# A change to a kernel

A Trainium2 kernel in Tile for eight cores. Each change is traced through the code before it is run; then its result is given, and at the end why.

## The inputs

From the reference program:

~~~python
kernel_name = 'mk_adj_preln_d2_adj_r2_f254b9'
~~~

The reference program's inputs, by name, type and shape, before any split over the cores:

~~~text
x: bfloat16 [2048, 256]
adj: bfloat16 [2048, 2048]
L0_gnn_W1: bfloat16 [256, 64]
L0_gnn_W2: bfloat16 [64, 64]
L0_gnn_W3: bfloat16 [256, 64]
L0_gnn_U1: bfloat16 [2, 256, 256]
L0_gnn_U2: bfloat16 [2, 256, 256]
L0_gnn_U3: bfloat16 [2, 256, 256]
L0_gnn_gamma: bfloat16 [256]
L0_gnn_beta: bfloat16 [256]
L1_gnn_W_sa: bfloat16 [256, 256]
L1_gnn_a_sa: bfloat16 [1, 512]
L1_gnn_W_gcnb: bfloat16 [256, 256]
L1_gnn_b_gcnb: bfloat16 [256]
L1_gnn_Wa: bfloat16 [1, 512]
L1_gnn_ba: bfloat16 [1]
L1_gnn_Wb: bfloat16 [1, 512]
L1_gnn_bb: bfloat16 [1]
~~~

## The kernel

This version passes the check below.

~~~python
from concourse import mybir
import concourse.bass as bass
from concourse.masks import make_identity
AF = mybir.ActivationFunctionType
OP = mybir.AluOpType
ET = mybir.EngineType
BF = mybir.dt.bfloat16
F32 = mybir.dt.float32
I16 = mybir.dt.int16
GROUPS = [list(range(8))]
CODE_LO = 14209
STEPS = [1024 >> k for k in range(11)]
BIG = 30000.0
def input_shard_spec():
    return {"x": (("core_a", "core_b", "hbm"), None)}
def kernel(tc, ins, outs):
    nc = tc.nc
    pid = nc.partition_id()
    with tc.sbuf_pool(name="sb", bufs=1) as sb, tc.psum_pool(name="ps", bufs=1) as ps:
        with tc.manual_schedule(engines={ET.PE, ET.DVE, ET.Activation, ET.Pool, ET.SP}):
            body(tc, nc, ins, outs[0], pid, sb, ps)
def body(tc, nc, ins, out, pid, sb, ps):
    V, A, P, T = nc.vector, nc.scalar, nc.gpsimd, nc.tensor
    cnt = [0]
    def st(shape, dt, name, tag=None):
        cnt[0] += 1
        nm = "%s_%d" % (name, cnt[0])
        return sb.tile(shape, dt, name=nm, tag=tag or nm)
    def pt(shape, dt, name, bank):
        cnt[0] += 1
        return ps.tile(shape, dt, name="%s_%d" % (name, cnt[0]), offset=2048 * bank)
    def gather(pairs, patterns):
        ctx = tc.collective(replica_groups=GROUPS, shared_outs=[o[:] for o, _ in pairs], sems=len(pairs))
        cc = ctx.__enter__()
        left = [len(pairs)]
        sends = []
        def mk(k):
            def f():
                o, s = pairs[k]
                inc = cc.remote_dma_broadcast_einops(o[:], s, remote_sem=cc.sems[k], repeat=patterns[k])
                cc.wait_inc(cc.sems[k], inc, acquire=[o[:]])
                left[0] -= 1
                if left[0] == 0:
                    ctx.__exit__(None, None, None)
            return f
        return [mk(k) for k in range(len(pairs))]
    xo = st([128, 2, 256], BF, "xo")
    nc.sync.dma_start(out=xo[:], in_=ins["x"].rearrange("(t p) d -> p t d", p=128))
    def loadw(key, k, n, eng, idx=None, dst=None):
        t = dst if dst is not None else st([128, k // 128, n], BF, key)[:]
        s = ins[key] if idx is None else ins[key][idx]
        eng.dma_start(out=t, in_=s.rearrange("(c p) n -> p c n", p=128))
        return t
    w1 = loadw("L0_gnn_W1", 256, 64, A)
    w2 = st([64, 64], BF, "w2")
    A.dma_start(out=w2[:], in_=ins["L0_gnn_W2"][:, :])
    w3 = loadw("L0_gnn_W3", 256, 64, A)
    adjT = st([128, 16, 256], BF, "adjT")
    adjr = [st([128, 2048], BF, "adjr", tag="ta%d" % i) for i in range(2)]
    for i in range(2):
        nc.sync.dma_start(out=adjr[i][:], in_=ins["adj"][bass.ds(pid * 256 + i * 128, 128), :])
    ident = st([128, 128], BF, "ident")
    make_identity(nc, ident[:])
    mhalf = st([128, 2], F32, "mhalf")
    P.memset(mhalf[:], -0.5)
    hall = st([128, 8, 2, 258], BF, "hall")
    kall1 = st([64, 8, 256], BF, "kall1")
    hx = st([128, 2, 258], BF, "hx")
    km1 = st([64, 256], BF, "km1")
    send_k1, send_h = gather([(kall1, km1[:]), (hall, hx[:])], ["R p f -> S p R f", "R p t f -> S p R t f"])
    V.memset(hx[:, :, 256:257], 1.0)
    V.memset(hx[:, :, 257:258], 0.0)
    ones = st([128, 128], BF, "ones")
    V.memset(ones[:], 1.0)
    eshift = st([128, 2, 256], BF, "eshift")
    V.memset(eshift[:], 0.0)
    w1T = st([64, 256], BF, "w1T")
    pp = pt([64, 256], BF, "w1Tp", 6)
    for c in range(2):
        T.transpose(pp[:, c * 128:(c + 1) * 128], w1[:, c, :], ident[:])
    A.copy(w1T[:], pp[:])
    w12 = st([128, 2, 64], BF, "w12")
    pp = pt([128, 2, 64], F32, "w12p", 7)
    for c in range(2):
        T.matmul(pp[:, c, :], w1T[:, c * 128:(c + 1) * 128], w2[:], start=True, stop=True)
    A.copy(w12[:], pp[:])
    def stats(src, name, i, mv):
        bs = st([128, 6], F32, name + "bs")
        V.bn_stats(out=bs[:], in_=src)
        V.bn_aggr(out=mv[:, i, :], in_=bs[:])
    def rstd(mv, sl, name, n, eps=1e-5):
        rs = st([128, n], F32, name + "rs")
        ve = st([128, n], F32, name + "ve")
        V.tensor_scalar(out=ve[:], in0=mv[:, sl, 1], scalar1=eps, scalar2=None, op0=OP.add)
        P.tensor_tensor(out=rs[:], in0=ve[:], in1=mhalf[:, 0:n], op=OP.pow)
        return rs
    mv0 = st([128, 2, 2], F32, "mv0")
    for i in range(2):
        stats(xo[:, i, :], "ln0", i, mv0)
    rs = rstd(mv0, slice(0, 2), "ln0", 2)
    nident = st([128, 128], BF, "nident")
    V.tensor_scalar(out=nident[:], in0=ident[:], scalar1=-1.0, scalar2=None, op0=OP.mult)
    for i in range(2):
        V.tensor_copy(eshift[:, i, i * 128:(i + 1) * 128], ident[:])
    xm = st([128, 2, 256], F32, "xm")
    for i in range(2):
        V.tensor_scalar(out=xm[:, i, :], in0=xo[:, i, :], scalar1=mv0[:, i, 0:1], scalar2=mv0[:, i, 0:1], op0=OP.max, op1=OP.subtract)
    for i in range(2):
        V.tensor_scalar(out=hx[:, i, 0:256], in0=xm[:, i, :], scalar1=rs[:, i:i + 1], scalar2=None, op0=OP.mult)
    adp = {}
    def adj_tr(i, hf, c0, c1):
        if c0 == 0:
            adp[i, hf] = pt([128, 8, 128], BF, "adp", 4 + 2 * i + hf)
        pp = adp[i, hf]
        for c in range(c0, c1):
            T.transpose(pp[:, c, :], adjr[i][:, (hf * 8 + c) * 128:(hf * 8 + c + 1) * 128], ident[:])
    def adj_ev(i, hf):
        dst = adjT[:, hf * 8:(hf + 1) * 8, i * 128:(i + 1) * 128]
        if hf == 0:
            A.copy(dst, adp[i, hf][:])
        else:
            V.tensor_copy(dst, adp[i, hf][:])
    adj_tr(0, 0, 0, 2)
    hT = st([128, 2, 256], BF, "hT")
    for i in range(2):
        isl = slice(i * 128, (i + 1) * 128)
        pp = pt([128, 2, 128], BF, "hTp", 2 + i)
        for c in range(2):
            T.transpose(pp[:, c, :], hx[:, i, c * 128:(c + 1) * 128], ident[:])
        if i == 0:
            A.copy(hT[:, :, isl], pp[:])
        else:
            V.tensor_copy(hT[:, :, isl], pp[:])
    adj_tr(0, 0, 2, 6)
    def qk(srcT, km, name, bk, bq):
        kp = pt([64, 256], F32, name + "kp", bk)
        for c in range(2):
            T.matmul(kp[:], w3[:, c, :], srcT[:, c, :], start=(c == 0), stop=(c == 1))
        qp = pt([64, 256], F32, name + "qp", bq)
        for c in range(2):
            T.matmul(qp[:], w12[:, c, :], srcT[:, c, :], start=(c == 0), stop=(c == 1))
        A.copy(km[:], kp[:])
        qT = st([64, 256], BF, name + "qT")
        V.tensor_copy(qT[:], qp[:])
        return qT
    qT = qk(hT, km1, "s1", 0, 1)
    send_k1()
    send_h()
    adj_tr(0, 0, 6, 8)
    adj_ev(0, 0)
    for i, hf in [(0, 1), (1, 0), (1, 1)]:
        adj_tr(i, hf, 0, 8)
        adj_ev(i, hf)
    maskb = st([128, 16, 256], BF, "maskb")
    def hc(c, lo=0, hi=257):
        return hall[:, c // 2, c % 2, lo:hi]
    adjc = st([128, 16, 256], BF, "adjc")
    V.memset(adjc[:, 0, 0:1], 0.0)
    S = nc.sync
    S.dma_start(out=adjc[:], in_=ins["adj"][:, bass.ds(pid * 256, 256)].rearrange("(c p) d -> p c d", p=128))
    wsa = loadw("L1_gnn_W_sa", 256, 256, S)
    acol = st([128, 2, 2], BF, "acol")
    for n in range(2):
        S.dma_start(out=acol[:, :, n:n + 1], in_=ins["L1_gnn_a_sa"][:, n * 256:(n + 1) * 256].rearrange("a (c p) -> p c a", p=128))
    u3 = st([128, 2, 512], BF, "u3")
    for s in range(2):
        loadw("L0_gnn_U3", 256, 256, S, s, u3[:, :, s * 256:(s + 1) * 256])
    u1 = [loadw("L0_gnn_U1", 256, 256, S, s) for s in range(2)]
    u2 = [loadw("L0_gnn_U2", 256, 256, S, s) for s in range(2)]
    bet = st([128, 256], BF, "bet")
    S.dma_start(out=bet[:], in_=ins["L0_gnn_beta"][:].partition_broadcast(128))
    gam = st([128, 256], BF, "gam")
    S.dma_start(out=gam[:], in_=ins["L0_gnn_gamma"][:].partition_broadcast(128))
    wgb = st([128, 2, 258], BF, "wgb")
    S.dma_start(out=wgb[:, :, 0:256], in_=ins["L1_gnn_W_gcnb"].rearrange("(c p) n -> p c n", p=128))
    wright = st([128, 2, 2], BF, "wright")
    for n, key in enumerate(["L1_gnn_Wa", "L1_gnn_Wb"]):
        S.dma_start(out=wgb[:, :, 256 + n:257 + n], in_=ins[key][:, 0:256].rearrange("a (c p) -> p c a", p=128))
        S.dma_start(out=wright[:, :, n:n + 1], in_=ins[key][:, 256:512].rearrange("a (c p) -> p c a", p=128))
    brow = st([1, 256], BF, "brow")
    S.dma_start(out=brow[:], in_=ins["L1_gnn_b_gcnb"][None, :])
    bab = st([128, 2], BF, "bab")
    S.dma_start(out=bab[:, 0:1], in_=ins["L1_gnn_ba"][:].partition_broadcast(128))
    S.dma_start(out=bab[:, 1:2], in_=ins["L1_gnn_bb"][:].partition_broadcast(128))
    tail_b = [st([128, 2048], BF, "tb") for _ in range(2)]
    tail_a = [st([128, 1024], BF, "tA") for i in range(2)]
    jrk = [st([128, 1408], BF, "jr") for _ in range(2)]
    class Search:
        def __init__(s, qT, kall, name, NA, side, before=None):
            s.name, s.NA, s.side = name, NA, side
            s.es, s.C9, s.t, s.cd, s.R, s.acc = [None] * 2, [None] * 2, [None] * 2, [None] * 2, [None] * 2, [None] * 2
            nm = [None] * 2
            big = [None] * 2
            for i in range(2):
                big[i] = pt([128, 2048], F32, name + "big", 4 * i)
                mx = st([128, 2], F32, name + "mx")
                for h in range(2):
                    for q in (2 * h, 2 * h + 1):
                        T.matmul(big[i][:, q * 512:(q + 1) * 512], qT[:, i * 128:(i + 1) * 128], kall[:, 2 * q:2 * q + 2, :], start=True, stop=True)
                    V.reduce_max(out=mx[:, h:h + 1], in_=big[i][:, h * 1024:(h + 1) * 1024], axis=mybir.AxisListType.X)
                nm[i] = st([128, 1], F32, name + "nm")
                V.tensor_scalar(out=nm[i][:], in0=mx[:, 0:1], scalar1=mx[:, 1:2], scalar2=-1.0, op0=OP.max, op1=OP.mult)
                if i == 0 and before is not None:
                    before()
                s.t[i] = st([128, 2], I16, name + "t")
                P.memset(s.t[i][:, 0:1], CODE_LO + STEPS[0])
                P.memset(s.t[i][:, 1:2], CODE_LO + STEPS[0] - 32768)
            for i in range(2):
                s.es[i] = st([128, 2048], BF, name + "e", tag="e%d" % i)
                z = st([128, 1], F32, name + "z")
                A.activation(s.es[i][:], big[i][:], AF.Exp, bias=nm[i][:], accum_out=z[:])
                s.C9[i] = st([128, 1], F32, name + "C")
                P.tensor_scalar(out=s.C9[i][:], in0=z[:], scalar1=0.9, scalar2=None, op0=OP.mult)
            s.half(0, 0)
        def half(s, n, i, other=None):
            t, e = s.t[i], s.es[i]
            NA = s.NA
            tp, tn = t[:, 0:1].bitcast(BF), t[:, 1:2].bitcast(BF)
            w = STEPS[n]
            s.R[i] = None
            if NA:
                s.R[i] = st([128, 1], F32, s.name + "R")
                A.activation(jrk[i][:, 0:NA], e[:, 0:NA], AF.Relu, bias=tn, accum_out=s.R[i][:])
                V.tensor_scalar(out=tail_b[i][:, 0:NA], in0=e[:, 0:NA], scalar1=tp, scalar2=tp, op0=OP.is_ge, op1=OP.mult)
            s.cd[i] = st([128, 2], I16, s.name + "cd")
            P.tensor_scalar(out=s.cd[i][:], in0=t[:], scalar1=(-1.0 if w == 1 else -w / 2.0), scalar2=None, op0=OP.add)
            if other is not None:
                s.fin(other, 1 - i)
            V.tensor_scalar(out=tail_a[i][:, 0:2048 - NA], in0=e[:, NA:], scalar1=tp, scalar2=None, op0=OP.max)
            V.tensor_scalar(out=tail_b[i][:, NA:], in0=e[:, NA:], scalar1=tp, scalar2=tp, op0=OP.is_lt, op1=OP.mult)
            acc = pt([128, 128], F32, s.name + "acc", 4 * i)
            s.acc[i] = acc
            nd, na = 16 - NA // 128, NA // 128
            for c in range(na):
                T.matmul(acc[:], ident[:], tail_b[i][:, c * 128:(c + 1) * 128], start=(c == 0), stop=False)
            for c in range(nd):
                T.matmul(acc[:], ident[:], tail_a[i][:, c * 128:(c + 1) * 128], start=(na == 0 and c == 0), stop=False)
            for c in range(na, 16):
                T.matmul(acc[:], nident[:], tail_b[i][:, c * 128:(c + 1) * 128], start=False, stop=(c == 15))
            if s.side:
                s.side.pop(0)()
        def fin(s, n, i):
            w = STEPS[n]
            F = st([128, 1], F32, s.name + "F")
            V.reduce_sum(out=F[:], in_=s.acc[i][:], axis=mybir.AxisListType.X)
            thr = s.C9[i]
            if s.R[i] is not None:
                thr = st([128, 1], F32, s.name + "thr")
                P.tensor_tensor(out=thr[:], in0=s.C9[i][:], in1=s.R[i][:], op=OP.subtract)
            u = st([128, 1], F32, s.name + "u")
            P.tensor_scalar(out=u[:], in0=F[:], scalar1=thr[:], scalar2=float(w), op0=OP.is_ge, op1=OP.mult)
            tn = st([128, 2], I16, s.name + "t")
            P.tensor_scalar(out=tn[:], in0=s.cd[i][:], scalar1=u[:], scalar2=None, op0=OP.add)
            s.t[i] = tn
        def run(s):
            N = len(STEPS)
            s.half(0, 1, 0)
            for n in range(1, N):
                s.half(n, 0, n - 1)
                s.half(n, 1, n)
            s.mask(0, N - 1)
            s.mask(1)
            while s.side:
                s.side.pop(0)()
        def mask(s, i, other=None):
            am = s.am[i] = st([128, 2048], BF, s.name + "am", tag="ta%d" % i)
            def ge(lo, hi):
                V.tensor_scalar(out=tail_b[i][:, lo:hi], in0=s.es[i][:, lo:hi], scalar1=s.t[i][:, 0:1].bitcast(BF), scalar2=None, op0=OP.is_ge)
            pieces = PIECES[i]
            ge(*pieces[0])
            for k, (lo, hi) in enumerate(pieces):
                if i == 1 and k + 1 < len(pieces):
                    ge(*pieces[k + 1])
                if i == 0 and k:
                    ge(lo, hi)
                V.tensor_tensor(out=am[:, lo:hi], in0=tail_b[i][:, lo:hi], in1=s.es[i][:, lo:hi], op=OP.mult)
                if k == 0 and other is not None:
                    s.fin(other, 1 - i)
        am = [None, None]
        def apply(s, rhs, fill, post):
            amT = st([128, 16, 256], BF, s.name + "amT", tag="amT")
            accs = [pt([128, 257], F32, s.name + "xap", 4 * i + 3) for i in range(2)]
            def tr(i, k):
                lo, hi = PIECES[i][k]
                n = (hi - lo) // 128
                pp = pt([128, n, 128], BF, s.name + "tp", (1, 2)[k] if i == 0 else (5, 6, 4)[k])
                for c in range(n):
                    T.transpose(pp[:, c, :], s.am[i][:, lo + c * 128:lo + (c + 1) * 128], ident[:])
                dst = amT[:, lo // 128:hi // 128, i * 128:(i + 1) * 128]
                if i == 1 and k > 0:
                    V.tensor_copy(dst, pp[:])
                else:
                    A.copy(dst, pp[:])
            def mm(i, k):
                lo, hi = PIECES[i][k]
                for c in range(lo // 128, hi // 128):
                    T.matmul(accs[i][:], amT[:, c, i * 128:(i + 1) * 128], rhs(c), start=(c == 0), stop=(c == 15))
            fill()
            tr(0, 0)
            tr(0, 1)
            mm(0, 0)
            tr(1, 0)
            tr(1, 1)
            tr(1, 2)
            mm(0, 1)
            for k in range(3):
                mm(1, k)
            post(accs)
    PIECES = [[(0, 1024), (1024, 2048)], [(0, 1024), (1024, 1536), (1536, 2048)]]
    y1 = st([128, 2, 256], BF, "y1")
    rc = st([128, 2, 2], F32, "rc")
    wm = st([128, 2, 512], BF, "wm")
    wall = st([128, 8, 2, 512], BF, "wall", tag="wall")
    y1T = st([128, 2, 256], BF, "y1T")
    D = {}
    def y_mm(i, g):
        def f():
            if g == 0:
                D[i] = pt([128, 257], F32, "yp", 2 + 4 * i)
            for c in range(g * 3, 16 if g == 4 else g * 3 + 3):
                T.matmul(D[i][:], adjT[:, c, i * 128:(i + 1) * 128], hc(c), start=(c == 0), stop=(c == 15))
        return f
    def cs_mm(i):
        def f():
            D["c", i] = pt([128, 1], F32, "csp", 3 + 4 * i)
            for c in range(16):
                T.matmul(D["c", i][:], adjc[:, c, i * 128:(i + 1) * 128], ones[:, 0:1], start=(c == 0), stop=(c == 15))
        return f
    def y_fin(i):
        def f():
            s = st([128, 2], F32, "rcs")
            V.tensor_scalar(out=s[:, 0:1], in0=D[i][:, 256:257], scalar1=1.0, scalar2=1e-12, op0=OP.add, op1=OP.max)
            V.tensor_scalar(out=s[:, 1:2], in0=D["c", i][:], scalar1=1.0, scalar2=1e-12, op0=OP.add, op1=OP.max)
            V.reciprocal(rc[:, i, :], s[:])
            V.tensor_tensor(out=y1[:, i, :], in0=D[i][:, 0:256], in1=hx[:, i, 0:256], op=OP.add)
            for k in range(2):
                V.tensor_scalar(out=wm[:, i, k * 256:(k + 1) * 256], in0=y1[:, i, :], scalar1=rc[:, i, k:k + 1], scalar2=None, op0=OP.mult)
        return f
    def w_x():
        gather([(wall, wm[:])], ["R p t f -> S p R t f"])[0]()
    def y1t(c):
        def f():
            pp = pt([128, 256], BF, "y1tp", 2 + 4 * c)
            for i in range(2):
                T.transpose(pp[:, i * 128:(i + 1) * 128], y1[:, i, c * 128:(c + 1) * 128], ident[:])
            A.copy(y1T[:, c, :], pp[:])
        return f
    vcol = st([128, 2, 1], BF, "vcol")
    vrep = st([128, 2, 128], BF, "vrep")
    wsaT = st([128, 2, 256], BF, "wsaT")
    arep = st([128, 2, 128], BF, "arep")
    vrb = st([128, 256], BF, "vrb")
    xb = st([128, 2, 256], F32, "xb")
    gh = st([128, 2], F32, "gh")
    def wsat(c):
        def f():
            pp = pt([128, 256], BF, "wsatp", 3 + 4 * c)
            for i in range(2):
                T.transpose(pp[:, i * 128:(i + 1) * 128], wsa[:, i, c * 128:(c + 1) * 128], ident[:])
            A.copy(wsaT[:, c, :], pp[:])
        return f
    def vcalc():
        pp = pt([128, 2], F32, "vp", 3)
        for m in range(2):
            for c in range(2):
                T.matmul(pp[:, m:m + 1], wsaT[:, c, m * 128:(m + 1) * 128], acol[:, c, 0:1], start=(c == 0), stop=(c == 1))
        A.copy(vcol[:, :, 0], pp[:])
        pr = pt([128, 256], F32, "vrp", 7)
        for c in range(2):
            T.matmul(pr[:], arep[:, c, :], wsaT[:, c, :], start=(c == 0), stop=(c == 1))
        A.copy(vrb[:], pr[:])
        for m in range(2):
            V.tensor_copy(vrep[:, m, :], vcol[:, m, :].to_broadcast([128, 128]))
    def misc():
        for c in range(2):
            P.tensor_copy(arep[:, c, :], acol[:, c, 1:2].to_broadcast([128, 128]))
        for i in range(2):
            P.tensor_tensor(out=xb[:, i, :], in0=xo[:, i, :], in1=bet[:], op=OP.add)
        P.tensor_scalar(out=gh[:], in0=bab[:], scalar1=0.5, scalar2=None, op0=OP.mult)
    side1 = [lambda: None, lambda: None]
    for i in range(2):
        side1 += [y_mm(i, g) for g in range(5)]
    side1 = side1[:7] + [cs_mm(0), y_fin(0)] + side1[7:] + [cs_mm(1), y_fin(1), w_x]
    s1 = Search(qT, kall1, "s1", 1408, side1)
    s1.run()
    vT = st([128, 4, 256], BF, "vT")
    def v_mm(k, c0, c1, bank):
        def f():
            if c0 == 0:
                D["v", k] = pt([128, 256], F32, "vp", bank)
            pp = D["v", k]
            for c in range(c0, c1):
                T.matmul(pp[:], wall[:, c // 2, c % 2, k * 128:(k + 1) * 128], adjT[:, c, :], start=(c == 0), stop=False)
            if c1 == 16:
                for i in range(2):
                    T.matmul(pp[:], wm[:, i, k * 128:(k + 1) * 128], eshift[:, i, :], start=False, stop=(i == 1))
        return f
    def v_ev(k):
        A.copy(vT[:, k, :], D["v", k][:])
    xa1 = st([128, 2, 256], BF, "xa1")
    xaT = st([128, 2, 256], BF, "xaT")
    km2 = st([64, 256], BF, "km2")
    kall2 = st([64, 8, 256], BF, "kall2")
    gx = st([128, 2, 258], BF, "gx")
    V.memset(gx[:, :, 256:257], 1.0)
    V.memset(gx[:, :, 257:258], 0.0)
    gall = st([128, 8, 2, 258], BF, "gall")
    send_k2, send_g = gather([(kall2, km2[:]), (gall, gx[:])], ["R p f -> S p R f", "R p t f -> S p R t f"])
    def res1(accs):
        for i in range(2):
            isl = slice(i * 128, (i + 1) * 128)
            rd = st([128, 1], F32, "rd")
            V.reciprocal(rd[:], accs[i][:, 256:257])
            V.tensor_scalar(out=xa1[:, i, :], in0=accs[i][:, 0:256], scalar1=rd[:], scalar2=None, op0=OP.mult)
            pp = pt([128, 2, 128], BF, "xaTp", 4 * i + 1)
            for c in range(2):
                T.transpose(pp[:, c, :], xa1[:, i, c * 128:(c + 1) * 128], ident[:])
            if i == 0:
                A.copy(xaT[:, :, isl], pp[:])
            else:
                V.tensor_copy(xaT[:, :, isl], pp[:])
    s1.apply(hc, lambda: v_mm(0, 0, 8, 0)(), res1)
    qT = qk(xaT, km2, "s2", 2, 6)
    send_k2()
    att = st([128, 2, 256], F32, "att")
    for i in range(2):
        pp = pt([128, 512], F32, "gp", 3 + 4 * i)
        for c in range(2):
            T.matmul(pp[:], xaT[:, c, i * 128:(i + 1) * 128], u3[:, c, :], start=(c == 0), stop=(c == 1))
        V.tensor_copy(gx[:, i, 0:256], pp[:, 256:512])
        A.copy(att[:, i, :], pp[:, 0:256])
    send_g()
    v_mm(0, 8, 16, 0)()
    v_ev(0)
    v_mm(1, 0, 5, 7)()
    for g in range(4):
        V.tensor_scalar(out=maskb[:, g * 4:(g + 1) * 4, :], in0=adjT[:, g * 4:(g + 1) * 4, :], scalar1=0.0, scalar2=BIG, op0=OP.is_equal, op1=OP.mult)
    misc()
    def before2():
        v_mm(1, 5, 16, 7)()
        v_ev(1)
    zfb = st([128, 2, 256], F32, "zfb")
    def fb(i, k):
        def f():
            pp = pt([128, 256], F32, "fbp", (3 if k == 0 else 2) + 4 * i)
            D["f", i, k] = pp
            u = (u1, u2)[k]
            for c in range(2):
                T.matmul(pp[:], y1T[:, c, i * 128:(i + 1) * 128], u[0][:, c, :], start=(c == 0), stop=False)
            for c in range(2):
                T.matmul(pp[:], vT[:, 2 * k + c, i * 128:(i + 1) * 128], u[1][:, c, :], start=False, stop=(c == 1))
        return f
    def fbs(i, k):
        def f():
            if k == 0:
                P.tensor_tensor(out=zfb[:, i, :], in0=att[:, i, :], in1=hx[:, i, 0:256], op=OP.add)
            V.scalar_tensor_tensor(out=zfb[:, i, :], in0=D["f", i, k][:], scalar=rc[:, i, k:k + 1], in1=zfb[:, i, :], op0=OP.mult, op1=OP.add)
        return f
    def seq(*fs):
        def f():
            for g in fs:
                g()
        return f
    side2 = [wsat(0), wsat(1), vcalc, y1t(0), y1t(1)]
    for k in (2, 3):
        for g in range(4):
            side2.append(v_mm(k, g * 4, g * 4 + 4, 2 + 4 * (k - 2)))
        side2[-1] = seq(side2[-1], lambda k=k: v_ev(k))
    for i in range(2):
        side2 += [fb(i, 0), seq(fb(i, 1), fbs(i, 0)), fbs(i, 1)]
    s2 = Search(qT, kall2, "s2", 1408, side2, before2)
    s2.run()
    h2xf = [st([128, 129], F32, "h2x%d" % i) for i in range(2)]
    h2f = [st([128, 8, 129], F32, "h2all%d" % i) for i in range(2)]
    send_h2 = gather([(h2f[i], h2xf[i][:]) for i in range(2)], ["R p f -> S p R f"] * 2)
    h2all = [h2f[i][:].rearrange("p r f -> p (r f)").bitcast(BF).rearrange("p (r f) -> p r f", f=258) for i in range(2)]
    x1 = st([128, 2, 256], F32, "x1")
    yy = st([128, 2, 256], F32, "yy")
    yn = st([128, 2, 256], F32, "yn")
    mv1 = st([128, 2, 2], F32, "mv1")
    mv2 = st([128, 2, 2], F32, "mv2")
    h2T = st([128, 2, 256], BF, "h2T")
    junk = st([128, 256], BF, "junk")
    def res2(accs):
        rd, rs1, rs2, ve = ([st([128, 1], F32, "sm") for _ in range(2)] for _ in range(4))
        bs = [st([128, 6], F32, "bs") for _ in range(2)]
        srp = [st([128, 1], F32, "srp") for _ in range(2)]
        xm = [st([128, 256], F32, "xm2") for _ in range(2)]
        hs = [h2xf[i][:].bitcast(BF) for i in range(2)]
        def pw(i, mv, rs):
            V.tensor_scalar(out=ve[i][:], in0=mv[:, i, 1:2], scalar1=1e-5, scalar2=None, op0=OP.add)
            P.tensor_tensor(out=rs[i][:], in0=ve[i][:], in1=mhalf[:, 0:1], op=OP.pow)
        ops = {
            "r": lambda i: V.reciprocal(rd[i][:], accs[i][:, 256:257]),
            "y": lambda i: V.scalar_tensor_tensor(out=yy[:, i, :], in0=accs[i][:, 0:256], scalar=rd[i][:], in1=zfb[:, i, :], op0=OP.mult, op1=OP.add),
            "b": lambda i: V.bn_stats(out=bs[i][:], in_=yy[:, i, :]),
            "a": lambda i: V.bn_aggr(out=mv1[:, i, :], in_=bs[i][:]),
            "v": lambda i: pw(i, mv1, rs1),
            "n": lambda i: V.scalar_tensor_tensor(out=yn[:, i, :], in0=yy[:, i, :], scalar=mv1[:, i, 0:1], in1=gam[:], op0=OP.subtract, op1=OP.mult),
            "x": lambda i: V.scalar_tensor_tensor(out=x1[:, i, :], in0=yn[:, i, :], scalar=rs1[i][:], in1=xb[:, i, :], op0=OP.mult, op1=OP.add),
            "B": lambda i: V.bn_stats(out=bs[i][:], in_=x1[:, i, :]),
            "A": lambda i: V.bn_aggr(out=mv2[:, i, :], in_=bs[i][:]),
            "V": lambda i: pw(i, mv2, rs2),
            "m": lambda i: V.tensor_scalar(out=xm[i][:], in0=x1[:, i, :], scalar1=mv2[:, i, 0:1], scalar2=mv2[:, i, 0:1], op0=OP.max, op1=OP.subtract),
            "s": lambda i: V.scalar_tensor_tensor(out=junk[:], in0=xm[i][:], scalar=1.0, in1=vrb[:], op0=OP.mult, op1=OP.mult, accum_out=srp[i][:]),
            "h": lambda i: (V.tensor_scalar(out=hs[i][:, 0:256], in0=xm[i][:], scalar1=rs2[i][:], scalar2=None, op0=OP.mult),
                            V.tensor_tensor(out=h2xf[i][:, 128:129], in0=srp[i][:], in1=rs2[i][:], op=OP.mult), send_h2[i]()),
        }
        for o in "r0 y0 b0 a0 v0 n0 r1 x0 y1 B0 b1 A0 a1 V0 v1 m0 n1 s0 x1 h0 B1 A1 V1 m1 s1 h1".split():
            ops[o[0]](int(o[1]))
        for i in range(2):
            pp = pt([128, 2, 128], BF, "h2Tp", 4 * i)
            for c in range(2):
                T.transpose(pp[:, c, :], hs[i][:, c * 128:(c + 1) * 128], ident[:])
            A.copy(h2T[:, :, i * 128:(i + 1) * 128], pp[:])
    s2.apply(lambda c: gall[:, c // 2, c % 2, 0:257], lambda: None, res2)
    oall = [st([128, 8, 256], BF, "oall%d" % i) for i in range(2)]
    om = [st([128, 256], BF, "om%d" % i) for i in range(2)]
    send_o = gather([(oall[i], om[i][:]) for i in range(2)], ["R p f -> S p R f"] * 2)
    slb = st([128, 256], F32, "slb")
    pp = pt([128, 256], F32, "slbp", 1)
    for c in range(2):
        T.matmul(pp[:], vrep[:, c, :], h2T[:, c, :], start=(c == 0), stop=(c == 1))
    A.copy(slb[:], pp[:])
    slp = pt([128, 2], F32, "slp", 2)
    for i in range(2):
        for c in range(2):
            T.matmul(slp[:, i:i + 1], h2T[:, c, i * 128:(i + 1) * 128], vcol[:, c, :], start=(c == 0), stop=(c == 1))
    alpha = st([128, 2], F32, "alpha")
    A.activation(alpha[:], slp[:], AF.Exp, scale=-0.01)
    xh = st([128, 2, 256], F32, "xh")
    zz = st([128, 16, 256], F32, "zz", tag="wall")
    ep = st([128, 16, 256], BF, "ep")
    nsr = [None, None]
    tp = [pt([128, 2, 128], F32, "tTp", 4 + i) for i in range(2)]
    npp = [pt([128, 2, 128], F32, "nTp", 6 + i) for i in range(2)]
    def chunk_ops(i):
        sr = h2f[i][:, :, 128]
        nsr[i] = st([128, 8], F32, "nsr")
        P.tensor_scalar(out=nsr[i][:], in0=sr, scalar1=-0.01, scalar2=None, op0=OP.mult)
        for r in range(8):
            c = 2 * r + i
            V.scalar_tensor_tensor(out=zz[:, c, :], in0=slb[:], scalar=h2f[i][:, r, 128:129], in1=maskb[:, c, :], op0=OP.add, op1=OP.max)
            A.activation(ep[:, c, :], zz[:, c, :], AF.Exp, scale=-0.99, bias=nsr[i][:, r:r + 1])
    isls = [slice(0, 128), slice(128, 256)]
    def acc_mm(dst, src, h, i):
        for r in range(8):
            c = 2 * r + h
            for k in range(2):
                T.matmul(dst[i][:, k, :], h2all[h][:, r, k * 128:(k + 1) * 128], src[:, c, isls[i]], start=(h == 0 and r == 0 and k == 0), stop=(h == 1 and r == 7 and k == 1))
    tT = st([128, 2, 256], BF, "tT")
    nT = st([128, 2, 256], BF, "nT")
    gt = [None, None]
    xps = [None, None]
    chunk_ops(0)
    for i in range(2):
        acc_mm(tp, adjT, 0, i)
    for i in range(2):
        acc_mm(tp, adjT, 1, i)
        V.tensor_copy(tT[:, :, isls[i]], tp[i][:])
    chunk_ops(1)
    for i in range(2):
        P.tensor_scalar(out=xh[:, i, :], in0=x1[:, i, :], scalar1=1.0, scalar2=0.5, op0=OP.mult, op1=OP.add)
    for i in range(2):
        isl = isls[i]
        xp = xps[i] = pt([128, 258], F32, "xbp", 2 + i)
        for c in range(2):
            T.matmul(xp[:], tT[:, c, isl], wgb[:, c, :], start=(c == 0), stop=False)
        for c in range(2):
            T.matmul(xp[:, 256:258], h2T[:, c, isl], wright[:, c, :], start=False, stop=False)
        T.matmul(xp[:, 0:256], ones[0:1, :], brow[:], start=False, stop=True)
    for i in range(2):
        acc_mm(npp, ep, 0, i)
    for i in range(2):
        gt[i] = st([128, 2], F32, "gt")
        for n in range(2):
            A.activation(gt[i][:, n:n + 1], xps[i][:, 256 + n:257 + n], AF.Tanh, scale=0.5, bias=gh[:, n:n + 1])
        P.tensor_scalar(out=gt[i][:], in0=gt[i][:], scalar1=0.5, scalar2=0.5, op0=OP.mult, op1=OP.add)
    t1s = []
    for i in range(2):
        t1 = st([128, 256], F32, "t1")
        V.tensor_scalar(out=t1[:], in0=xps[i][:, 0:256], scalar1=gt[i][:, 1:2], scalar2=None, op0=OP.mult)
        t1s.append(t1)
    for i in range(2):
        isl = isls[i]
        acc_mm(npp, ep, 1, i)
        ap = pt([128, 257], F32, "xap2", 0 + i)
        dp = ap[:, 256:257]
        for c in range(16):
            T.matmul(dp, ep[:, c, isl], ones[:, 0:1], start=(c == 0), stop=(c == 15))
        V.tensor_copy(nT[:, :, isl], npp[i][:])
        sc = st([128, 4], F32, "sc")
        V.tensor_scalar(out=sc[:, 0:1], in0=dp, scalar1=alpha[:, i:i + 1], scalar2=1e-5, op0=OP.mult, op1=OP.add)
        V.reciprocal(sc[:, 1:2], sc[:, 0:1])
        V.tensor_scalar(out=sc[:, 2:3], in0=sc[:, 1:2], scalar1=alpha[:, i:i + 1], scalar2=gt[i][:, 0:1], op0=OP.mult, op1=OP.mult)
        for c in range(2):
            T.matmul(ap[:, 0:256], nT[:, c, isl], wsa[:, c, :], start=(c == 0), stop=(c == 1))
        t1 = t1s[i]
        V.scalar_tensor_tensor(out=t1[:], in0=ap[:, 0:256], scalar=sc[:, 2:3], in1=t1[:], op0=OP.mult, op1=OP.add)
        A.activation(t1[:], t1[:], AF.Tanh, scale=0.5)
        V.scalar_tensor_tensor(out=om[i][:], in0=t1[:], scalar=0.5, in1=xh[:, i, :], op0=OP.mult, op1=OP.add)
        send_o[i]()
        nc.sync.dma_start(out=out.rearrange("(r t p) d -> p r t d", r=8, t=2)[:, :, i, :], in_=oall[i][:])
~~~

## The check

Each version is built for the chip and then run in the instruction-level simulator with its race detector on. The run must end, and the outputs must be finite and agree with the reference within bounds. A version can fail by a data race, a semaphore race, a deadlock, NaN or inf, wrong values, a read of memory that it has not written, or a refusal by the build. The simulator fills memory that was never written with NaN and refuses most reads of bytes that still belong to an earlier tile. Tile gives a tile its slot at its first write; tiles of one tag take their slots in the order in which the code first writes them, while other ready work may be reordered; a deadlock over slots is found when the kernel is built.

## Change 1, to the kernel above

~~~diff
--- before.py
+++ after.py
@@ -74,6 +74,11 @@
     V.memset(ones[:], 1.0)
     eshift = st([128, 2, 256], BF, "eshift")
     V.memset(eshift[:], 0.0)
+    def warm(n, bank):
+        pp = pt([128, 512], F32, "warm", bank)
+        for _ in range(n):
+            T.matmul(pp[:], ident[:], eshift[:].rearrange("p a b -> p (a b)"), start=True, stop=True)
+    warm(4, 5)
     w1T = st([64, 256], BF, "w1T")
     pp = pt([64, 256], BF, "w1Tp", 6)
     for c in range(2):
@@ -120,6 +125,7 @@
             A.copy(dst, adp[i, hf][:])
         else:
             V.tensor_copy(dst, adp[i, hf][:])
+    warm(3, 5)
     adj_tr(0, 0, 0, 2)
     hT = st([128, 2, 256], BF, "hT")
     for i in range(2):
@@ -177,30 +183,28 @@
     for n, key in enumerate(["L1_gnn_Wa", "L1_gnn_Wb"]):
         S.dma_start(out=wgb[:, :, 256 + n:257 + n], in_=ins[key][:, 0:256].rearrange("a (c p) -> p c a", p=128))
         S.dma_start(out=wright[:, :, n:n + 1], in_=ins[key][:, 256:512].rearrange("a (c p) -> p c a", p=128))
-    brow = st([1, 256], BF, "brow")
-    S.dma_start(out=brow[:], in_=ins["L1_gnn_b_gcnb"][None, :])
-    bab = st([128, 2], BF, "bab")
-    S.dma_start(out=bab[:, 0:1], in_=ins["L1_gnn_ba"][:].partition_broadcast(128))
-    S.dma_start(out=bab[:, 1:2], in_=ins["L1_gnn_bb"][:].partition_broadcast(128))
+    brow = st([1, 258], BF, "brow")
+    S.dma_start(out=brow[:, 0:256], in_=ins["L1_gnn_b_gcnb"][None, :])
+    S.dma_start(out=brow[:, 256:257], in_=ins["L1_gnn_ba"][None, :])
+    S.dma_start(out=brow[:, 257:258], in_=ins["L1_gnn_bb"][None, :])
     tail_b = [st([128, 2048], BF, "tb") for _ in range(2)]
     tail_a = [st([128, 1024], BF, "tA") for i in range(2)]
     jrk = [st([128, 1408], BF, "jr") for _ in range(2)]
     class Search:
-        def __init__(s, qT, kall, name, NA, side, before=None):
+        def __init__(s, qT, kall, name, NA, side, before):
             s.name, s.NA, s.side = name, NA, side
             s.es, s.C9, s.t, s.cd, s.R, s.acc = [None] * 2, [None] * 2, [None] * 2, [None] * 2, [None] * 2, [None] * 2
             nm = [None] * 2
             big = [None] * 2
             for i in range(2):
                 big[i] = pt([128, 2048], F32, name + "big", 4 * i)
-                mx = st([128, 2], F32, name + "mx")
-                for h in range(2):
-                    for q in (2 * h, 2 * h + 1):
-                        T.matmul(big[i][:, q * 512:(q + 1) * 512], qT[:, i * 128:(i + 1) * 128], kall[:, 2 * q:2 * q + 2, :], start=True, stop=True)
-                    V.reduce_max(out=mx[:, h:h + 1], in_=big[i][:, h * 1024:(h + 1) * 1024], axis=mybir.AxisListType.X)
+                for q in range(4):
+                    T.matmul(big[i][:, q * 512:(q + 1) * 512], qT[:, i * 128:(i + 1) * 128], kall[:, 2 * q:2 * q + 2, :], start=True, stop=True)
+                mx = st([128, 1], F32, name + "mx")
+                V.reduce_max(out=mx[:], in_=big[i][:], axis=mybir.AxisListType.X)
                 nm[i] = st([128, 1], F32, name + "nm")
-                V.tensor_scalar(out=nm[i][:], in0=mx[:, 0:1], scalar1=mx[:, 1:2], scalar2=-1.0, op0=OP.max, op1=OP.mult)
-                if i == 0 and before is not None:
+                V.tensor_scalar(out=nm[i][:], in0=mx[:], scalar1=-1.0, scalar2=None, op0=OP.mult)
+                if i == 0:
                     before()
                 s.t[i] = st([128, 2], I16, name + "t")
                 P.memset(s.t[i][:, 0:1], CODE_LO + STEPS[0])
@@ -295,8 +299,9 @@
                 lo, hi = PIECES[i][k]
                 for c in range(lo // 128, hi // 128):
                     T.matmul(accs[i][:], amT[:, c, i * 128:(i + 1) * 128], rhs(c), start=(c == 0), stop=(c == 15))
-            fill()
+            fill[0]()
             tr(0, 0)
+            fill[1]()
             tr(0, 1)
             mm(0, 0)
             tr(1, 0)
@@ -351,7 +356,6 @@
     arep = st([128, 2, 128], BF, "arep")
     vrb = st([128, 256], BF, "vrb")
     xb = st([128, 2, 256], F32, "xb")
-    gh = st([128, 2], F32, "gh")
     def wsat(c):
         def f():
             pp = pt([128, 256], BF, "wsatp", 3 + 4 * c)
@@ -376,12 +380,11 @@
             P.tensor_copy(arep[:, c, :], acol[:, c, 1:2].to_broadcast([128, 128]))
         for i in range(2):
             P.tensor_tensor(out=xb[:, i, :], in0=xo[:, i, :], in1=bet[:], op=OP.add)
-        P.tensor_scalar(out=gh[:], in0=bab[:], scalar1=0.5, scalar2=None, op0=OP.mult)
     side1 = [lambda: None, lambda: None]
     for i in range(2):
         side1 += [y_mm(i, g) for g in range(5)]
     side1 = side1[:7] + [cs_mm(0), y_fin(0)] + side1[7:] + [cs_mm(1), y_fin(1), w_x]
-    s1 = Search(qT, kall1, "s1", 1408, side1)
+    s1 = Search(qT, kall1, "s1", 1408, side1, lambda: warm(9, 7))
     s1.run()
     vT = st([128, 4, 256], BF, "vT")
     def v_mm(k, c0, c1, bank):
@@ -419,7 +422,7 @@
                 A.copy(xaT[:, :, isl], pp[:])
             else:
                 V.tensor_copy(xaT[:, :, isl], pp[:])
-    s1.apply(hc, lambda: v_mm(0, 0, 8, 0)(), res1)
+    s1.apply(hc, (v_mm(0, 0, 8, 0), v_mm(0, 8, 12, 0)), res1)
     qT = qk(xaT, km2, "s2", 2, 6)
     send_k2()
     att = st([128, 2, 256], F32, "att")
@@ -430,14 +433,14 @@
         V.tensor_copy(gx[:, i, 0:256], pp[:, 256:512])
         A.copy(att[:, i, :], pp[:, 0:256])
     send_g()
-    v_mm(0, 8, 16, 0)()
+    v_mm(0, 12, 16, 0)()
     v_ev(0)
-    v_mm(1, 0, 5, 7)()
+    v_mm(1, 0, 11, 7)()
     for g in range(4):
         V.tensor_scalar(out=maskb[:, g * 4:(g + 1) * 4, :], in0=adjT[:, g * 4:(g + 1) * 4, :], scalar1=0.0, scalar2=BIG, op0=OP.is_equal, op1=OP.mult)
     misc()
     def before2():
-        v_mm(1, 5, 16, 7)()
+        v_mm(1, 11, 16, 7)()
         v_ev(1)
     zfb = st([128, 2, 256], F32, "zfb")
     def fb(i, k):
@@ -509,11 +512,12 @@
         for o in "r0 y0 b0 a0 v0 n0 r1 x0 y1 B0 b1 A0 a1 V0 v1 m0 n1 s0 x1 h0 B1 A1 V1 m1 s1 h1".split():
             ops[o[0]](int(o[1]))
         for i in range(2):
+            warm((8, 6)[i], 6)
             pp = pt([128, 2, 128], BF, "h2Tp", 4 * i)
             for c in range(2):
                 T.transpose(pp[:, c, :], hs[i][:, c * 128:(c + 1) * 128], ident[:])
             A.copy(h2T[:, :, i * 128:(i + 1) * 128], pp[:])
-    s2.apply(lambda c: gall[:, c // 2, c % 2, 0:257], lambda: None, res2)
+    s2.apply(lambda c: gall[:, c // 2, c % 2, 0:257], (lambda: None, lambda: None), res2)
     oall = [st([128, 8, 256], BF, "oall%d" % i) for i in range(2)]
     om = [st([128, 256], BF, "om%d" % i) for i in range(2)]
     send_o = gather([(oall[i], om[i][:]) for i in range(2)], ["R p f -> S p R f"] * 2)
@@ -550,54 +554,57 @@
                 T.matmul(dst[i][:, k, :], h2all[h][:, r, k * 128:(k + 1) * 128], src[:, c, isls[i]], start=(h == 0 and r == 0 and k == 0), stop=(h == 1 and r == 7 and k == 1))
     tT = st([128, 2, 256], BF, "tT")
     nT = st([128, 2, 256], BF, "nT")
-    gt = [None, None]
-    xps = [None, None]
+    aps = [pt([128, 257], F32, "xap2", i) for i in range(2)]
     chunk_ops(0)
-    for i in range(2):
-        acc_mm(tp, adjT, 0, i)
-    for i in range(2):
-        acc_mm(tp, adjT, 1, i)
-        V.tensor_copy(tT[:, :, isls[i]], tp[i][:])
     chunk_ops(1)
+    for h in range(2):
+        for i in range(2):
+            acc_mm(tp, adjT, h, i)
+    for i in range(2):
+        P.tensor_copy(tT[:, :, isls[i]], tp[i][:])
     for i in range(2):
         P.tensor_scalar(out=xh[:, i, :], in0=x1[:, i, :], scalar1=1.0, scalar2=0.5, op0=OP.mult, op1=OP.add)
-    for i in range(2):
-        isl = isls[i]
-        xp = xps[i] = pt([128, 258], F32, "xbp", 2 + i)
-        for c in range(2):
-            T.matmul(xp[:], tT[:, c, isl], wgb[:, c, :], start=(c == 0), stop=False)
-        for c in range(2):
-            T.matmul(xp[:, 256:258], h2T[:, c, isl], wright[:, c, :], start=False, stop=False)
-        T.matmul(xp[:, 0:256], ones[0:1, :], brow[:], start=False, stop=True)
-    for i in range(2):
-        acc_mm(npp, ep, 0, i)
-    for i in range(2):
-        gt[i] = st([128, 2], F32, "gt")
-        for n in range(2):
-            A.activation(gt[i][:, n:n + 1], xps[i][:, 256 + n:257 + n], AF.Tanh, scale=0.5, bias=gh[:, n:n + 1])
-        P.tensor_scalar(out=gt[i][:], in0=gt[i][:], scalar1=0.5, scalar2=0.5, op0=OP.mult, op1=OP.add)
-    t1s = []
-    for i in range(2):
-        t1 = st([128, 256], F32, "t1")
-        V.tensor_scalar(out=t1[:], in0=xps[i][:, 0:256], scalar1=gt[i][:, 1:2], scalar2=None, op0=OP.mult)
-        t1s.append(t1)
-    for i in range(2):
-        isl = isls[i]
-        acc_mm(npp, ep, 1, i)
-        ap = pt([128, 257], F32, "xap2", 0 + i)
-        dp = ap[:, 256:257]
-        for c in range(16):
-            T.matmul(dp, ep[:, c, isl], ones[:, 0:1], start=(c == 0), stop=(c == 15))
-        V.tensor_copy(nT[:, :, isl], npp[i][:])
-        sc = st([128, 4], F32, "sc")
-        V.tensor_scalar(out=sc[:, 0:1], in0=dp, scalar1=alpha[:, i:i + 1], scalar2=1e-5, op0=OP.mult, op1=OP.add)
-        V.reciprocal(sc[:, 1:2], sc[:, 0:1])
-        V.tensor_scalar(out=sc[:, 2:3], in0=sc[:, 1:2], scalar1=alpha[:, i:i + 1], scalar2=gt[i][:, 0:1], op0=OP.mult, op1=OP.mult)
-        for c in range(2):
-            T.matmul(ap[:, 0:256], nT[:, c, isl], wsa[:, c, :], start=(c == 0), stop=(c == 1))
-        t1 = t1s[i]
-        V.scalar_tensor_tensor(out=t1[:], in0=ap[:, 0:256], scalar=sc[:, 2:3], in1=t1[:], op0=OP.mult, op1=OP.add)
-        A.activation(t1[:], t1[:], AF.Tanh, scale=0.5)
-        V.scalar_tensor_tensor(out=om[i][:], in0=t1[:], scalar=0.5, in1=xh[:, i, :], op0=OP.mult, op1=OP.add)
+    def n_mm(h, r):
+        c = 2 * r + h
+        for i in range(2):
+            for k in range(2):
+                T.matmul(npp[i][:, k, :], h2all[h][:, r, k * 128:(k + 1) * 128], ep[:, c, isls[i]], start=(c == 0 and k == 0), stop=(c == 15 and k == 1))
+        for i in range(2):
+            T.matmul(aps[i][:, 256:257], ep[:, c, isls[i]], ones[:, 0:1], start=(c == 0), stop=(c == 15))
+    for r in range(8):
+        n_mm(0, r)
+    xps = [pt([128, 258], F32, "xbp", 2 + i) for i in range(2)]
+    for i in range(2):
+        xp = xps[i]
+        for c in range(2):
+            T.matmul(xp[:], tT[:, c, isls[i]], wgb[:, c, :], start=(c == 0), stop=False)
+        for c in range(2):
+            T.matmul(xp[:, 256:258], h2T[:, c, isls[i]], wright[:, c, :], start=False, stop=False)
+        T.matmul(xp[:], ones[0:1, :], brow[:], start=False, stop=True)
+    for r in range(8):
+        n_mm(1, r)
+    gt = st([128, 2, 2], F32, "gt")
+    for i in range(2):
+        A.activation(gt[:, i, :], xps[i][:, 256:258], AF.Tanh, scale=0.5)
+    V.tensor_copy(nT[:, :, isls[0]], npp[0][:])
+    A.copy(nT[:, :, isls[1]], npp[1][:])
+    P.tensor_scalar(out=gt[:], in0=gt[:], scalar1=0.5, scalar2=0.5, op0=OP.mult, op1=OP.add)
+    for i in range(2):
+        for c in range(2):
+            T.matmul(aps[i][:, 0:256], nT[:, c, isls[i]], wsa[:, c, :], start=(c == 0), stop=(c == 1))
+    sc = [st([128, 2], F32, "sc") for _ in range(3)]
+    t1s = [st([128, 256], F32, "t1") for _ in range(2)]
+    for i in range(2):
+        V.tensor_scalar(out=sc[0][:, i:i + 1], in0=aps[i][:, 256:257], scalar1=alpha[:, i:i + 1], scalar2=1e-5, op0=OP.mult, op1=OP.add)
+    V.tensor_scalar(out=t1s[0][:], in0=xps[0][:, 0:256], scalar1=gt[:, 0, 1:2], scalar2=None, op0=OP.mult)
+    V.reciprocal(sc[1][:], sc[0][:])
+    V.tensor_scalar(out=t1s[1][:], in0=xps[1][:, 0:256], scalar1=gt[:, 1, 1:2], scalar2=None, op0=OP.mult)
+    for i in range(2):
+        V.tensor_scalar(out=sc[2][:, i:i + 1], in0=sc[1][:, i:i + 1], scalar1=alpha[:, i:i + 1], scalar2=gt[:, i, 0:1], op0=OP.mult, op1=OP.mult)
+    for i in range(2):
+        V.scalar_tensor_tensor(out=t1s[i][:], in0=aps[i][:, 0:256], scalar=sc[2][:, i:i + 1], in1=t1s[i][:], op0=OP.mult, op1=OP.add)
+        A.activation(t1s[i][:], t1s[i][:], AF.Tanh, scale=0.5)
+    for i in range(2):
+        V.scalar_tensor_tensor(out=om[i][:], in0=t1s[i][:], scalar=0.5, in1=xh[:, i, :], op0=OP.mult, op1=OP.add)
         send_o[i]()
         nc.sync.dma_start(out=out.rearrange("(r t p) d -> p r t d", r=8, t=2)[:, :, i, :], in_=oall[i][:])
~~~

### Trace

1. The diff, hunk by hunk.
 - `warm(n, bank)`: a [128, 512] fp32 PSUM tile, called as `warm(4, 5)` and `warm(3, 5)`, reading `ident` and `eshift`.
 - `brow` grows to [1, 258]; two DMAs fill columns 256 and 257; `bab` goes.
 - `Search.__init__`: one `reduce_max` over 2048 columns, `mx` [128, 1], `before` is always called.
 - `apply`: `fill[0]()` and `fill[1]()` around `tr(0, 0)`.
 - `gh` goes, with its write in `misc`.
 - `s1` receives `warm(9, 7)`.
 - `v_mm` splits: key 0 into 0-8, 8-12, 12-16; key 1 into 0-11, 11-16.
 - `res2`: `warm((8, 6)[i], 6)`.
 - Tail: `aps` in banks 0 and 1, `tT` copied on `P`, `n_mm`, `xps` in banks 2 and 3, `gt` [128, 2, 2], `nT` split over V and A, three `sc` tiles.

2. `warm` operands. [128, 512] fp32 is 2048 bytes per partition, exactly one bank. The moving operand is `eshift` [128, 2, 256] bf16, rearranged to [128, 512]: legal. Who writes it before the first call? `V.memset(eshift[:], 0.0)` stands just above, and `make_identity` wrote `ident`. The second call comes after the two `V.tensor_copy(eshift[:, i, ...], ident[:])` lines, and finite values are all it needs. Bank 5 is next taken by `adp[0, 1]` (4 + 0 + 1), a later tile at that offset. The warm tile is never read, and both users write it from TensorE in program order. Closed.

3. `warm(9, 7)` in `before`. For i = 0, `big[0]` takes banks 0-3, then the warm tile takes bank 7, then `big[1]` takes banks 4-7. Does anything in bank 7 still need reading? The last occupant is `adp[1, 1]` (4 + 2 + 1 = 7), evacuated by `V.tensor_copy` in `adj_ev(1, 1)`, emitted before the search. The new tile follows that release. `big[1]`, q = 3, then overwrites the warm output with `start=True`. Closed.

4. The maximum. The old form took max(mx0, mx1) times -1 over two halves; the new one takes the maximum of columns 0 to 2047 in one read of four banks. The four matmuls q = 0, 1, 2, 3 write them first. `nm` is the same value.

5. `fill` and the `v_mm` split. In `s1.apply`, `v_mm(0, 0, 8, 0)` creates `D["v", 0]` in bank 0 with start at c = 0; `v_mm(0, 8, 12, 0)` has c0 = 8 and reuses it; `v_mm(0, 12, 16, 0)` finishes with the two `eshift` matmuls and stop at i = 1. Does anything else take bank 0 in between? `tr` uses 1, 2, 5, 6, 4; `accs` 3 and 7; `xaTp` 1 and 5; `qk` 2 and 6; `gp` 3 and 7. None takes 0. Key 1: 0-11, then 11-16, in bank 7, c = 0..15 once each. In `before2`, emitted at i = 0, bank 7 still holds it until `v_ev(1)`, ahead of `big[1]`. The second `apply` passes a tuple of two lambdas. Closed.

6. `warm(..., 6)` in `res2`. For i = 1, `tr(1, 1)` used bank 6 and V evacuated it into `amT` before `mm(1, 1)`. `accs` sit in 3 and 7. The next user of bank 6 is `npp[0]`. `h2Tp` uses 4 and 0. Closed.

7. `brow` and the gates. The last bias matmul is now `T.matmul(xp[:], ones[0:1, :], brow[:], start=False, stop=True)`: stationary [1, 128], moving [1, 258], output [128, 258]. The three DMAs write columns 0-255, 256 and 257. The `AF.Tanh` with scale 0.5 gives tanh(0.5·(x + b)), and the old form had bias `gh` = 0.5·b: equal. `gh` and `bab` have no reader left. 258·4 = 1032 bytes, inside one bank.

8. `aps` accumulation. Column 256 of bank 0 receives starts at c = 0 only. The visits are c = 0, 2, ..., 14, then 1, 3, ..., 15; stop is at c = 15. Does the later `start=(c == 0)` on `aps[i][:, 0:256]` harm it? By the Trainium skill's PSUM page, the first matmul of a group clears the written bits of the whole bank and leaves the data; column 256 is complete by then and only read. Those matmuls follow c = 15 on TensorE. Its value survives.

9. `npp` accumulation. At c = 0, k = 0 starts and clears the bank's bits; k = 1 then overwrites columns whose bits are clear. Middle trip c = 8 adds. Last trip c = 15, k = 1 stops. Banks 6 and 7 hold nothing else. `tp` in banks 4 and 5 keeps the same flags. Bank 1 for `aps[1]` was `slbp`, read by `A.copy(slb[:], pp[:])` earlier; banks 2 and 3 for `xps` follow `slp`, read by the `alpha` activation, and `xap`, read in `res2`.

10. The copy of `tT`. The old line was `V.tensor_copy(tT[:, :, isls[i]], tp[i][:])`. The new line is `P.tensor_copy(tT[:, :, isls[i]], tp[i][:])`, with `V, A, P, T = nc.vector, nc.scalar, nc.gpsimd, nc.tensor`. Where does the source live? `tp = [pt([128, 2, 128], F32, "tTp", 4 + i) for i in range(2)]`, and `pt` calls `ps.tile`, with `ps` from `tc.psum_pool`. For i = 0 the source is bank 4, for i = 1 bank 5. So a GpSimd instruction names a PSUM operand as input. The Trainium skill's PSUM page says that GpSimd has no PSUM port at all, and that an operation of it with a PSUM operand fails the back end's verifier.

11. Could the engine be moved? The call is made on `nc.gpsimd` explicitly, not on an engine-agnostic form, and the kernel runs under `manual_schedule` with Pool among its engines. The other new or kept `P` lines read SBUF only, among them `gt`, `xh` from `x1`, `nsr` from `h2f`, `thr`, `u`. The `P.tensor_copy` of `arep` reads `acol`, in SBUF. So the `tT` line is the sole illegal operand, and it is unconditional.

12. The rest of the tail. `gt[:, i, :]` is [128, 2] from `xps[i][:, 256:258]`; index 1 scales `t1s`, index 0 enters `sc[2]`, as before. `sc[0]` columns 0 and 1 are both written before `V.reciprocal(sc[1][:], sc[0][:])`. `nT` halves are written by V and A from banks 6 and 7 before the `wsa` matmuls. Each `V.scalar_tensor_tensor` has one PSUM tensor input. These stand.

13. Weighing. The warm tiles, the re-split accumulations, the folded gate bias and the regrouped tail all close by their own lines. The operand of step 10 does not depend on any schedule and is met before a simulation could start. The forecast is that the build refuses the kernel at the GpSimd copy out of `tp`.

Verdict before the run: the build refuses it (chance of passing: 2 in 100).

### Result

The version was refused by the build.

~~~text
ValueError: I-2673 (InstTensorCopy): ins[0], tensor 'tTp_505_2565', is in PSUM, which the Pool engine (nc.gpsimd) cannot read or write, and the compiler refuses it. Issue this instruction on nc.vector or nc.scalar, or give it a tensor in SBUF
~~~

## Trying a fix

Step 10 already found this fault: the message's `InstTensorCopy` with `ins[0]` tile `tTp` is `P.tensor_copy` reading `tp`, in bank 4 or 5. Of the two engines the message allows, `nc.vector` made this copy in the passing kernel. Step 11 finds no other Pool operand in PSUM.

~~~diff
--- before.py
+++ after.py
@@ -562,5 +562,5 @@
             acc_mm(tp, adjT, h, i)
     for i in range(2):
-        P.tensor_copy(tT[:, :, isls[i]], tp[i][:])
+        V.tensor_copy(tT[:, :, isls[i]], tp[i][:])
     for i in range(2):
         P.tensor_scalar(out=xh[:, i, :], in0=x1[:, i, :], scalar1=1.0, scalar2=0.5, op0=OP.mult, op1=OP.add)
~~~

VectorE may read the two fp32 PSUM tiles and write bf16 to SBUF. Both copies follow `chunk_ops(1)` on V, which needs nothing made from `tT`, so no cycle arises. No tile or byte is added. The remaining risk is a fault in the regrouped tail that the refusal hid, such as column 256 of `aps` read after a later start in its bank; the data stays there, so passing is likely. Chance of passing: 91 in 100.

The patched version passed the check.

The run confirms that reading `tp` on VectorE removes the build's refusal and that no second fault lay behind it; the patched version was not run on a chip. The patch cures the fault for the check. It gives up only the change's move of these two copies off the Vector queue. On that queue they now follow `chunk_ops(1)`, which they preceded in the kernel before the change. `nc.scalar`, which the message also allows, was not tried.

## Why change 1 failed

The deciding rule is one of access: the Trainium skill's PSUM page states that GpSimd has no access to PSUM, while VectorE may read it. Schedule, loop trip and data play no part. The kernel before the change copied `tp` with `V.tensor_copy`, which is what protected it.

On a chip. The build refuses this version, so no program exists and nothing reaches a chip.

On a chip. The build refuses this version, so no program exists and nothing reaches a chip.

The trace in hindsight. The forecast before the first run was right, and step 10 decided it by tracing `P` to `nc.gpsimd` and `tp` to the PSUM pool. Step 11 holds too.

Three statements are false. Step 2 says "Bank 5 is next taken by `adp[0, 1]`" for the warm tiles; that holds for `warm(3, 5)`, but after `warm(4, 5)` the next taker is the second warm tile. Step 6 says "The next user of bank 6 is `npp[0]`"; for `warm(8, 6)` it is the tile of `warm(6, 6)`. Step 12 says "Each `V.scalar_tensor_tensor` has one PSUM tensor input"; that holds for the one that reads `aps[i][:, 0:256]`, but the one that writes `om[i]` reads `t1s[i]` and `xh`, and the one that writes `zz` reads `slb` and `maskb`, all in SBUF. None of the three touches the verdict, and for step 12 the rule is at most one PSUM tensor input per Vector instruction.

The patched version keeps the warm tiles, the `aps` column 256 and the `brow` bias, and its pass settles the doubts over them as far as the check goes.

To carry over. When a change moves an instruction to `nc.gpsimd`, follow each operand back to its pool: one PSUM operand is enough for the build to refuse the kernel.
